# A change to a kernel

A Trainium2 kernel in Tile. Each change is traced through the code before it is run; then its result is given, and at the end why.

## The inputs

From the reference program:

~~~python
kernel_name = 'mk_seq_preln_d4_jaxref_r8_2dfd1f'
~~~

The reference program's inputs, by name, type and shape:

~~~text
L0_attn_x: float32 [4, 1024, 128]
L0_attn_Wq: float32 [128, 128]
L0_attn_Wk: float32 [128, 128]
L0_attn_Wv: float32 [128, 128]
L0_attn_Wb: float32 [128, 8]
L0_attn_ln_w: float32 [128]
L0_attn_ln_b: float32 [128]
L0_ffn_W1: float32 [128, 512]
L0_ffn_b1: float32 [512]
L0_ffn_quantum_phases: float32 [512]
L0_ffn_quantum_weights_real: float32 [512]
L0_ffn_quantum_weights_imag: float32 [512]
L0_ffn_W2: float32 [512, 128]
L0_ffn_b2: float32 [128]
L1_attn_W_Q: float32 [128, 128]
L1_attn_W_KV: float32 [128, 256]
L1_attn_W1: float32 [128, 128]
L1_attn_b1: float32 [128]
L1_attn_W2: float32 [128, 128]
L1_attn_b2: float32 [128]
L1_ffn_gate_w: float32 [128, 8]
L1_ffn_gate_b: float32 [8]
L1_ffn_expert_w: float32 [8, 128, 128]
L1_ffn_expert_b: float32 [8, 128]
L2_attn_Wq: float32 [128, 128]
L2_attn_bq: float32 [128]
L2_attn_Wk: float32 [128, 128]
L2_attn_bk: float32 [128]
L2_attn_Wv: float32 [128, 1024]
L2_attn_bv: float32 [1024]
L2_attn_gamma: float32 [128]
L2_attn_beta: float32 [128]
L2_ffn_W_r: float32 [128, 128]
L2_ffn_W_k: float32 [128, 128]
L2_ffn_W_v: float32 [128, 128]
L2_ffn_mu_r: float32 [128]
L2_ffn_mu_k: float32 [128]
L3_attn_q_w: float32 [128, 128]
L3_attn_k_w: float32 [128, 128]
L3_attn_v_w: float32 [128, 128]
L3_attn_out_w: float32 [128, 128]
L3_attn_out_b: float32 [128]
L3_ffn_w_gate: float32 [8, 128]
L3_ffn_w1: float32 [8, 128, 64]
L3_ffn_w2: float32 [8, 64, 128]
L3_ffn_w3: float32 [8, 128, 64]
L3_ffn_sw1: float32 [128, 128]
L3_ffn_sw2: float32 [128, 128]
L3_ffn_sw3: float32 [128, 128]
L3_ffn_expert_bias: float32 [8]
~~~

## The kernel

This version passes the check below. Parts that the changes do not touch are left out, as marked.

~~~python
import math
from contextlib import ExitStack
import concourse.bass as bass
import concourse.tile as tile
from concourse import mybir
from concourse._compat import with_exitstack
from concourse.masks import make_identity
F32 = mybir.dt.float32
AF = mybir.ActivationFunctionType
ALU = mybir.AluOpType
AX = mybir.AxisListType
PSUM = bass.MemoryType.PSUM
P = 128
NB, SEQ, D = 4, 1024, 128
TPB = SEQ // P
# ... lines 16 to 20 left out
class Net:
# ... lines 22 to 72 left out
    def layernorm(self, twice=None):
        tc = self.tc
        with tc.tile_pool(name="ln", bufs=2) as pool, tc.tile_pool(name="ln_ps", bufs=4, space=PSUM) as ps:
# ... lines 76 to 81 left out
    def ln_moments(self, pool, b, twice=None):
# ... lines 83 to 87 left out
        if twice is None:
# ... lines 89 to 141 left out
    def ln_scale(self, pool, ps, b, by, twice=None):
# ... lines 143 to 145 left out
        for n in range(TPB // 4):
# ... lines 147 to 151 left out
            if twice is not None:
# ... lines 153 to 170 left out
    def l0_attn(self):
        nc, tc = self.nc, self.tc
        wkvb, wq, ln_w, ln_b = self.l0
        H, HD, C = 8, 16, 32
        NS, LAG = SEQ // C, 15
# ... lines 176 to 178 left out
        with ExitStack() as c_:
            one = c_.enter_context(tc.tile_pool(name="dn1", bufs=1))
            two = c_.enter_context(tc.tile_pool(name="dn2", bufs=2))
            dram = c_.enter_context(tc.tile_pool(name="dnd", bufs=1, space=bass.MemoryType.DRAM))
            ld = dram.tile([NS, NB, H, C, C], F32, tag="ld", name="ld")
            td = dram.tile([NS, NB, H, C, C], F32, tag="td", name="td")
# ... lines 185 to 197 left out
            vk = one.tile([P, NS, H, 2 * HD], F32, tag="vk", name="vk")
            beta = one.tile([P, NS, H], F32, tag="beta", name="beta")
            rn = one.tile([P, NS, H], F32, tag="rn", name="rn")
# ... lines 201 to 209 left out
            above = one.tile([P, C, C], F32, tag="above", name="above")
# ... lines 211 to 245 left out
            psm = c_.enter_context(tc.tile_pool(name="dnm", bufs=2, space=PSUM))
            sp = psp.tile([P, 2, NB, 64], F32, tag="sp", name="sp")
            z = ups[0].rearrange("p a b -> p (a b)")
            def no_state():
                for g in range(2):
                    mm(
                        sp[:, g].rearrange("p a b -> p (a b)"), lhsT=z[:, 0:P], rhs=z, start=g == 0, stop=True,
                        skip_group_check=True,
                    )
# ... lines 255 to 267 left out
            def normalize(i):
                xns[i] = xn = two.tile([P, NB, D], F32, tag="xn", name="xn")
                for b in range(NB):
                    rows = self.x[:, b * TPB + i, :]
                    sl, bl = srs[:, b, i : i + 1], snm[:, b, i : i + 1]
                    if i < 2:
                        nc.scalar.activation(xn[:, b, :], rows, AF.Identity, bias=bl, scale=sl)
                    else:
                        nc.gpsimd.tensor_scalar(xn[:, b, :], rows, sl, bl, ALU.mult, ALU.add)
            def turn(i):
                xn = xns.pop(i)
                for b in range(NB):
                    nc.tensor.transpose(xp[:, b, :], xn[:, b, :], self.ident)
                nc.scalar.copy(
                    tok[:, 4 * i : 4 * i + 4].rearrange("p c (b t) -> p b c t", b=NB),
                    xp.rearrange("p b (c t) -> p b c t", c=4),
                )
# ... lines 285 to 289 left out
            def rest(i):
                vbs[i] = [psm.tile([P, 2, 136], F32, tag="sm", name="vp") for _ in range(2)]
                for j in range(4):
                    mm(vbs[i][j // 2][:, j % 2, :], lhsT=tok[:, 4 * i + j], rhs=wkvb[:, P:], start=True, stop=True)
            def project(i):
                keys(i)
                rest(i)
            def take_keys(i):
                c4 = slice(4 * i, 4 * i + 4)
                nc.scalar.copy(vk[:, c4, :, 0:HD], half(i).rearrange("p c (h d) -> p c h d", h=H))
                sqs[i] = sq = two.tile([P, 4, H, HD], F32, tag="on", name="sq", bufs=3)
                nc.gpsimd.tensor_mul(sq, vk[:, c4, :, 0:HD], vk[:, c4, :, 0:HD])
            def gate(i):
                sgs[i] = sg = two.tile([P, 1024], F32, tag="mt", name="sg")[:, 0 : 4 * 136].rearrange("p (c d) -> p c d", c=4)
                for k, vp in enumerate(vbs[i]):
                    nc.scalar.activation(sg[:, 2 * k : 2 * k + 2, :], vp, AF.Sigmoid)
            def strengths(i):
                nc.vector.tensor_copy(beta[:, 4 * i : 4 * i + 4, :], sgs[i][:, :, P:])
            def gated(i):
                vs[i] = v = two.tile([P, 4, D], F32, tag="on", name="v", bufs=3)
                for k, vp in enumerate(vbs.pop(i)):
                    own = slice(2 * k, 2 * k + 2)
                    nc.vector.tensor_mul(v[:, own, :], vp[:, :, 0:P], sgs[i][:, own, 0:P])
                    yield
                del sgs[i]
            def values(i):
                c4 = slice(4 * i, 4 * i + 4)
                nc.gpsimd.tensor_mul(
                    vk[:, c4, :, HD:], vs.pop(i).rearrange("p c (h d) -> p c h d", h=H),
                    beta[:, c4, :].unsqueeze(3).to_broadcast([P, 4, H, HD]),
                )
            def squares(i):
                nc.vector.tensor_reduce(rn[:, 4 * i : 4 * i + 4, :], sqs.pop(i), axis=AX.X, op=ALU.add)
            def roots(lo, hi):
                nc.scalar.activation(rn[:, lo:hi, :], rn[:, lo:hi, :], AF.Sqrt)
            def inverses(lo, hi):
                own = rn[:, lo:hi, :]
                nc.vector.tensor_scalar_max(own, own, 1e-12)
                nc.vector.reciprocal(own, own)
# ... lines 329 to 335 left out
            def flip(c):
# ... lines 337 to 345 left out
                yield
# ... lines 347 to 351 left out
            def gram(c):
                kt, bt = kT[c]
                sc = score(kt, bt, 0)
                yield
# ... lines 356 to 363 left out
            def solve(n, part):
# ... lines 365 to 368 left out
                for j in range(PARTS[part], PARTS[part + 1]):
                    yield
# ... lines 371 to 376 left out
                    yield
# ... lines 378 to 382 left out
            def by_turns(runs):
                while runs:
                    runs = [r for r in runs if next(r, self) is not self]
                    yield
# ... lines 387 to 402 left out
                wp = psm.tile([P, 2, P], F32, tag="sm", name="wp")
# ... lines 404 to 419 left out
                    upper.unsqueeze(1).unsqueeze(2).to_broadcast([P, 4, 2, P]),
                )
                del kT[c]
                return mt
            outs = {}
            def of(n):
                return self.x.rearrange("p (b t) d -> p t b d", b=NB)[:, n]
            def reload(n):
                o = two.tile([P, NB, D], F32, tag="on", name="on", bufs=3)
                nc.sync.dma_start(o, od[:, n * P : (n + 1) * P, :].rearrange("b p d -> p b d"))
                outs[n] = [o]
            def moments(n):
                o = outs[n][0]
                mv = two.tile([P, NB, 2], F32, tag="mv", name="mv", bufs=3)
                for b in range(NB):
                    st = two.tile([P, 6], F32, tag="st", name="st", bufs=4)
                    nc.vector.bn_stats(st, o[:, b, :])
                    nc.vector.bn_aggr(mv[:, b, :], st)
                outs[n].append(mv)
            def root(n):
                rs = two.tile([P, NB], F32, tag="rs", name="rs")
                nc.scalar.activation(rs, outs[n][1][:, :, 1], AF.Sqrt, bias=self.eps)
                outs[n].append(rs)
            def norm(n):
                o, mv, rs = outs.pop(n)
                nc.vector.reciprocal(rs, rs)
                for b in range(NB):
                    nc.vector.scalar_tensor_tensor(o[:, b, :], o[:, b, :], mv[:, b, 0:1], ln_w, ALU.subtract, ALU.mult)
                    xs = of(n)[:, b, :]
                    nc.vector.scalar_tensor_tensor(xs, o[:, b, :], rs[:, b : b + 1], xs, ALU.mult, ALU.add)
            def next_moments(n):
                for b in range(NB):
                    nc.vector.bn_stats(self.st0[:, b, n, :], of(n)[:, b, :])
            wus = {}
            def every(k):
                n = (slot - k) // 4
                return (n,) if (slot - k) % 4 == 0 and 0 <= n < NS // 4 else ()
            parts = {}
            for n in range(NS // 4):
                for i in range(8):
                    when = 4 * n - 10 + i
                    if n == 0:
                        when = -10 + i // 2
                    elif n == 1:
                        when = -6 + i
                    parts.setdefault(when, {}).setdefault(n, []).append(i)
            def several(n, own):
                for i in own:
                    yield from solve(n, i)
            def busy(n):
                for _ in range(n):
                    mm(wide[:, 0, 0:256], lhsT=z[:, 0:P], rhs=z, start=True, stop=True)
            def both(g):
                for _ in g:
                    pass
            busy(34)
            for b in range(NB):
                for i in range(TPB):
                    nc.vector.bn_stats(self.st0[:, b, i, :], self.x[:, b * TPB + i, :])
                    if (b, i) == (NB - 1, 1):
                        combine(0, 2)
                        normalize(0)
                        turn(0)
                        normalize(1)
                        project(0)
                        turn(1)
                        keys(1)
            take_keys(0)
            take_keys(1)
            combine(2, TPB)
            squares(0)
            squares(1)
            roots(0, 8)
            inverses(0, 8)
            gate(0)
            strengths(0)
            both(gated(0))
            first = [(flip(c), gram(c)) for c in range(4)]
            def go(c, k, end=False):
                if end:
# ... lines 500 to 578 stand in the diff
                ahead = []
# ... lines 580 to 588 stand in the diff
                    for g in range(2):
                        with_state(up, wus.pop(c) if g else wus[c], g)
                if 0 <= c + LAG + 1 < NS:
                    ahead.append(flip(c + LAG + 1))
                if 4 <= c + LAG < NS:
                    ahead.append(gram(c + LAG))
                for step in ahead[0:1]:
                    next(step)
                for step in ahead[1:]:
                    next(step)
                if run:
                    ux = two.tile([P, 2, NB, 64], F32, tag="ux", name="ux")
                    for b in range(NB):
                        nc.scalar.mul(ux[:, :, b, :], up, nbb[:, b : b + 1])
                for step in ahead[0:1]:
                    next(step, None)
                if run:
                    u = ups[c % 2]
# ... lines 607 to 617 stand in the diff
                    for g in range(2):
                        mm(
                            sp[:, g].rearrange("p a b -> p (a b)"),
                            lhsT=kns[c % len(kns)][:, 4 * g : 4 * g + 4, :].rearrange("p a b -> p (a b)"),
                            rhs=ux[:, g].rearrange("p a b -> p (a b)"), start=False, stop=True, skip_group_check=True,
                        )
                    if c + 1 < NS:
                        for j in range(4):
                            r, d = slice(32 * j, 32 * j + HD), slice(HD * j, HD * j + HD)
                            nc.scalar.copy(Ss[(c + 1) % 2][r, :, :, d], sp[r, :, :, d])
                new = apply(c + 1) if 0 <= c + 1 < NS else None
                if run:
                    oT = psm.tile([P, 2, P], F32, tag="sm", name="oT")
                    for g in range(2):
                        for j in range(4):
                            mm(
                                oT[32 * j : 32 * j + 32, g, :], lhsT=u[:, 4 * g + j, :], rhs=mt[:, 2 * j + g, :],
                                start=True, stop=True,
                            )
                    ot = two.tile([P, 2, P], F32, tag="ot", name="ot")
                    nc.scalar.copy(ot, oT)
                if new is not None:
                    wus[c + 1] = wu = two.tile([P, 2, P], F32, tag="wu", name="wu")
                    nc.scalar.copy(wu, new)
                if 0 <= c + 2 < NS:
                    late[c + 2] = attend(c + 2)
                for g in range(2):
                    for i in every(g - 4):
                        query(i, g)
                if run:
                    op = psm.tile([P, 2, 64], F32, tag="sm", name="op")
                    for g in range(2):
                        with_state(op, qs[c // 4][:, c % 4], g, g == 0)
                    for g in range(2):
                        mm(
                            op[:, g, :], lhsT=ot[:, g, :], rhs=pick.rearrange("p j v -> p (j v)"),
                            start=False, stop=True, skip_group_check=True,
                        )
                    o = two.tile([P, D], F32, tag="o", name="o")
                    nc.scalar.copy(o, op.rearrange("p g d -> p (g d)"))
                    nc.sync.dma_start(od[:, c * C : (c + 1) * C, :], o)
                if 0 <= slot < TPB:
                    nc.gpsimd.tensor_add(of(slot), of(slot), ln_b.unsqueeze(1).to_broadcast([P, NB, D]))
                if slot in reloads:
                    reload(reloads.index(slot))
                if slot - 1 in reloads:
                    moments(reloads.index(slot - 1))
                if slot - 2 in reloads:
                    norm(reloads.index(slot - 2))
                if slot - 3 in reloads:
                    next_moments(reloads.index(slot - 3))
    def l0_ffn_load(self):
        W2 = self.w["L0_ffn_W2"]
        self.f0 = dict(
            W1=self.mat("L0_ffn_W1"),
            W2=self.load("L0_ffn_W2", W2.rearrange("(c p) d -> p c d", p=P), [P, 4, D]),
            b1=self.mat("L0_ffn_b1"), th=self.mat("L0_ffn_quantum_phases"),
            wr=self.mat("L0_ffn_quantum_weights_real"), wi=self.mat("L0_ffn_quantum_weights_imag"),
            b2=self.spread("L0_ffn_b2"),
        )
    def turns(self, pool, r, shape):
        nc = self.nc
        n = pool.tile(shape, F32, tag="rnd", name="rnd")
        nc.vector.tensor_scalar(n, r, MAGIC, MAGIC, ALU.add, ALU.subtract)
        nc.vector.tensor_sub(r, r, n)
    def l0_ffn(self, behind):
        nc, tc, f = self.nc, self.tc, self.f0
        NF = 4
        INV = 1.0 / (2.0 * math.pi)
        TWO_PI = 6.283185
        with ExitStack() as c_:
            ln = c_.enter_context(tc.tile_pool(name="f0l", bufs=2))
            few = c_.enter_context(tc.tile_pool(name="f0m", bufs=4))
            lps = c_.enter_context(tc.tile_pool(name="f0q", bufs=2, space=PSUM))
            two = c_.enter_context(tc.tile_pool(name="f0", bufs=3))
            one = c_.enter_context(tc.tile_pool(name="f0c", bufs=1))
            ph = c_.enter_context(tc.tile_pool(name="f0h", bufs=3, space=PSUM))
            po = c_.enter_context(tc.tile_pool(name="f0o", bufs=2, space=PSUM))
            pk = c_.enter_context(tc.tile_pool(name="f0k", bufs=1, space=PSUM))
            ang = one.tile([P, 3, NF], F32, tag="ang", name="ang")
# ... lines 698 to 764 left out
    def l1_attn(self):
# ... lines 766 to 769 left out
        with ExitStack() as c_:
# ... lines 771 to 775 left out
            def project(bs, few, ln, lps, ps):
                by = self.ln_roots(few, bs)
                if bs[0] == 0:
                    self.l1_mask(ln, mask)
                for b, m in zip(bs, by):
                    self.ln_scale(ln, lps, b, m)
                    for s in range(0, SEQ, 512):
                        for dst, cols in ((kT, slice(0, 128)), (vT, slice(128, 256))):
                            pp = ps.tile([P, 512], F32, tag="pp" if ps.name == "f0k" else "hp", name="pp")
                            nc.tensor.matmul(
                                pp, lhsT=wkv[:, cols], rhs=self.tok(b * TPB + s // P, 512), start=True, stop=True
                            )
                            at = dst[:, s // CH : (s + 512) // CH, b, :]
                            px = pp.rearrange("p (c t) -> p c t", t=CH)
                            if dst is kT:
                                nc.vector.tensor_copy(at, px)
                            else:
                                nc.scalar.copy(at, px)
            self.l0_ffn(project)
# ... lines 795 to 798 left out
        with tc.tile_pool(name="l1o", bufs=2) as two, tc.tile_pool(name="l1q", bufs=2, space=PSUM) as ps:
# ... lines 800 to 836 left out
    def l1_rounds(self, keep, kT, vT, mask):
# ... lines 838 to 846 left out
        with ExitStack() as c_:
# ... lines 848 to 855 left out
            both = one.tile([P, 2], F32, tag="both", name="both")
            nc.vector.memset(both[:, 0:1], 1.0)
            nc.vector.memset(both[:, 1:2], 0.5)
# ... lines 859 to 873 left out
                    self.all = two.tile([P, ITERS + 2, 2, P], F32, tag="all", name="all", bufs=3)
# ... lines 875 to 974 left out
            for c in range(NC):
# ... lines 976 to 1027 left out
                mm(ub, lhsT=q.dh, rhs=both, start=True, stop=True)
# ... lines 1029 to 1124 left out
    def gates(self, pool, psum, w, bias, t0=0, n=NT):
# ... lines 1126 to 1130 left out
        if bias is None:
# ... lines 1132 to 1143 left out
    def l1_ffn(self):
# ... lines 1145 to 1147 left out
        with ExitStack() as c:
            ln = c.enter_context(tc.tile_pool(name="f1l", bufs=2))
            lps = c.enter_context(tc.tile_pool(name="f1q", bufs=2, space=PSUM))
# ... lines 1151 to 1156 left out
            ps = c.enter_context(tc.tile_pool(name="f1p", bufs=2, space=PSUM))
# ... lines 1158 to 1162 left out
                sm = one.tile([P, TPB], F32, tag="sm", name="sm")
# ... lines 1164 to 1216 left out
    def attentions(self):
# ... lines 1218 to 1221 left out
        LAG = 11
# ... lines 1223 to 1231 left out
        with ExitStack() as c:
# ... lines 1233 to 1241 left out
            vp = sm.tile([P, P], F32, tag="sm", name="vp")
# ... lines 1243 to 1254 left out
            cp = sm.tile([P, 1], F32, tag="sm", name="cp")
# ... lines 1256 to 1281 left out
            state = [dict(q=qring[m % 3], k=kring[m % 3]) for m in range(M)]
            batch = [dict() for _ in range(2 * NB)]
            for m, st in enumerate(state):
                L = st["L"] = two_ if m < three.first else three
                st["b"], st["g"] = divmod(m - L.first, L.G)
                st["n"] = st["b"] + (NB if L is three else 0)
# ... lines 1288 to 1290 left out
            def pair(name):
                return [pap.tile([P, 512], F32, tag="pa", name=name) for _ in range(2)]
# ... lines 1293 to 1304 left out
            def value(n):
# ... lines 1306 to 1312 left out
                if L is three:
# ... lines 1314 to 1323 left out
            def project(n, name):
                ba = batch[n]
                L, b = ba["L"], ba["b"]
                w_, col_ = (L.wk, L.kcol) if name == "k" else (L.wq, L.qcol)
                ba[name] = t = wide(name)
                pp = pair("pp")
                for i in range(2):
                    nc.tensor.matmul(pp[i], lhsT=w_, rhs=self.tok(b * TPB + 4 * i, 512), start=True, stop=True)
                lo, hi = halves(t)
                if col_ is None:
                    nc.scalar.copy(lo, pp[0])
                    nc.vector.tensor_copy(hi, pp[1])
                else:
                    nc.scalar.activation(lo, pp[0], AF.Identity, bias=col_)
                    if n < 2:
                        nc.scalar.activation(hi, pp[1], AF.Identity, bias=col_)
                    else:
                        nc.vector.tensor_scalar_add(hi, pp[1], col_)
# ... lines 1342 to 1363 left out
            def negate(m, h):
                st = state[m]
                bm, nm = st["bm"][h], nms[h]
                if st["L"] is two_:
# ... lines 1368 to 1395 left out
            def scan(m, turn, hp):
                st = state[m]
                i, n = turn // 2, turn % 2
# ... lines 1399 to 1410 left out
            def block_maxima(st, out, n, ps):
                if st["L"] is three and n == 1:
# ... lines 1413 to 1417 left out
            def scan_alone(m, turn):
                st = state[m]
                i, n = turn // 2, turn % 2
                bm = maxima(m)
                banks = [bank() for _ in range(4)] if n else pair("pa") + pair("pa")
# ... lines 1423 to 1430 left out
            def weigh(m, turn, js, banks):
                st = state[m]
                n, kc = turn // TPB, turn % TPB
                es = st.setdefault("es", {})
                if turn not in es:
                    es[turn] = two.tile([P, 4, 512], F32, tag="es", name="es", bufs=3)
                for j, pb in zip(js, banks):
# ... lines 1438 to 1442 left out
                def exps():
                    for j, pb in zip(js, banks):
                        nc.scalar.activation(es[turn][:, j, :], pb, AF.Exp, scale=st["L"].scale)
                return exps
            def bank(name="pb"):
                return sm.tile([P, 512], F32, tag="sm", name=name)
            def gather(m, turn, alone):
                st = state[m]
                g, H = st["g"], st["L"].H
                n, kc = turn // TPB, turn % TPB
                if turn == 0:
                    st["oT"] = two.tile([P, SEQ], F32, tag="oT", name="oT")
                es, po = st["es"].pop(turn), bank("po")
# ... lines 1456 to 1473 left out
            def at(turn, rnd, what, *args):
                jobs.setdefault((turn, rnd), []).append((what, args))
# ... lines 1476 to 1484 left out
            def heads(n):
# ... lines 1486 to 1497 left out
                def turn():
                    ov = o.rearrange("p (s r) -> p r s", r=8)
                    tp = turned("tp2", lambda r: ov[:, r, :])
                    ob = wide("w0").rearrange("p (h r d) -> p h r d", h=H, r=8)
                    for i in range(2):
                        own = slice(4 * i, 4 * i + 4)
                        nc.vector.tensor_mul(
                            ob.rearrange("p h r d -> p r h d")[:, own], tp[i].rearrange("p (r h d) -> p r h d", r=4, h=H),
                            rec[:, own].unsqueeze(3).to_broadcast([P, 4, H, HD]),
                        )
                    nc.gpsimd.tensor_add(xs, xs, ob.rearrange("p h r d -> p h (r d)"))
                return weights, turn
            def mixed_heads(n):
# ... lines 1511 to 1526 left out
                def turn():
                    tp = turned("tp2", lambda i: o[:, i * P : i * P + P])
                    for i, s in enumerate(four):
                        nc.vector.tensor_mul(
                            att[:, s].rearrange("p i (h d) -> p i h d", h=H), tp[i].rearrange("p (i h d) -> p i h d", i=4, h=H),
                            rec[:, s].unsqueeze(3).to_broadcast([P, 4, H, HD]),
                        )
# ... lines 1534 to 1541 left out
                return weights, turn, back, out
# ... lines 1543 to 1605 left out
            def receptance(key):
                rp = products("rp", lambda i: key["mr"][:, i * P : i * P + P], wr)
                key["r"] = wide("w3")
                for r, p in zip(halves(key["r"]), rp):
# ... lines 1610 to 1618 left out
            def squares(key, half):
                s = slice(512 * half, 512 * half + 512)
                nc.gpsimd.tensor_mul(key["ka"][:, s], key["ka"][:, s], key["ka"][:, s])
            def values(key):
                vp = products("vp", lambda i: key["ka"][:, i * P : i * P + P], wh)
                for r, p in zip(halves(key["r"]), vp):
                    nc.vector.scalar_tensor_tensor(r, r, 1.0, p, ALU.add, ALU.mult)
# ... lines 1626 to 1630 left out
            def finish(n):
                for i, step in enumerate((heads if n < NB else mixed_heads)(n)):
                    at(batch[n]["last"] + LAG + 21 + 2 * i, 1, step)
            for n in range(2 * NB):
                L, t = batch[n]["L"], batch[n]["first"] * TURNS
                batch[n]["last"] = u = t + (L.G - 1) * TURNS
                if 0 < n < 2 * NB - 1:
                    at(u + 4, 1, project, n + 1, "k")
                    at(u + 7, 1, project, n + 1, "q")
                if n != 1:
                    at(t + 4, 1, value, n)
                at(u + LAG + TURNS + 2, 1, finish, n)
                if n < NB:
# ... lines 1644 to 1655 left out
                    at(f + 26, 1, squares, key[1], 0)
                    at(f + 26, 1, squares, key[1], 1)
                    at(f + 28, 1, values, key[1])
# ... lines 1659 to 1682 left out
            for name in ("k", "q"):
                project(0, name)
                spread(0, name)
            for i, (what, args) in enumerate(((project, (1, "k")), (project, (1, "q")), (value, (1,)))):
# ... lines 1687 to 1692 left out
            def roots():
                by.extend(self.ln_roots(two, range(NB - 1)))
# ... lines 1695 to 1702 left out
            at(ends + 1, 1, roots)
# ... lines 1704 to 1734 left out
    def l2_attn_load(self):
        self.a2 = dict(
# ... lines 1737 to 1745 left out
    def l3_attn_load(self):
        self.a3 = dict(
# ... lines 1748 to 1750 left out
    def l3_ffn_load(self):
# ... lines 1752 to 1755 left out
        self.f3 = dict(
            gate=self.mat("L3_ffn_w_gateT"), w13=w13,
# ... lines 1758 to 1773 left out
    def l3_ffn(self):
# ... lines 1775 to 1777 left out
        with ExitStack() as c:
            one = c.enter_context(tc.tile_pool(name="f3c", bufs=1))
            two = c.enter_context(tc.tile_pool(name="f3", bufs=2))
            ps = c.enter_context(tc.tile_pool(name="f3p", bufs=2, space=PSUM))
# ... lines 1782 to 1798 left out
            score = self.gates(one, ps, f["gate"], None)
# ... lines 1800 to 1922 left out
def kernel(**inputs):
    import numpy as np
    import concourse.bacc as bacc
    from concourse.bass_utils import run_bass_kernel_spmd
    laid = dict(inputs)
# ... lines 1928 to 1948 left out
~~~

## The check

Each version is built for the chip and then run in the instruction-level simulator with its race detector on. The run must end, and the outputs must be finite and agree with the reference within bounds. A version can fail by a data race, a semaphore race, a deadlock, NaN or inf, wrong values, a read of memory that it has not written, or a refusal by the build. The simulator fills memory that was never written with NaN and refuses most reads of bytes that still belong to an earlier tile. Tile gives a tile its slot at its first write; tiles of one tag take their slots in the order in which the code first writes them, while other ready work may be reordered; a deadlock over slots is found when the kernel is built.

## Change 1, to the kernel above

~~~diff
--- before.py
+++ after.py
@@ -500,79 +500,79 @@
                     next(first[c][k], None)
                 else:
                     next(first[c][k])
+            def enter(i):
+                turn(i)
+                project(i)
+            def leave(i):
+                take_keys(i)
+                gate(i)
+                strengths(i)
+                both(gated(i))
+                squares(i)
             go(0, 0)
             go(0, 0, True)
             go(1, 0)
             go(0, 1)
+            rest(1)
             go(1, 0, True)
-            go(0, 1, True)
-            rest(1)
             gate(1)
             strengths(1)
             both(gated(1))
+            go(0, 1, True)
+            normalize(2)
             go(2, 0)
             go(1, 1)
+            normalize(3)
+            enter(2)
             go(2, 0, True)
             go(1, 1, True)
+            leave(2)
             go(3, 0)
-            values(0)
             go(2, 1)
-            normalize(2)
+            normalize(4)
+            enter(3)
             go(3, 0, True)
             go(2, 1, True)
+            leave(3)
+            values(0)
+            normalize(5)
             go(3, 1)
-            values(1)
-            turn(2)
-            project(2)
+            enter(4)
             go(3, 1, True)
-            normalize(3)
-            projects = dict(zip((-11, -9, -7, -5, -3), range(3, TPB)))
-            takes = dict(zip((-12, -10, -8, -6, -4, -2), range(2, TPB)))
-            norms = {-9: (8, 16), -1: (16, NS)}
-            def finish(i):
-                if i is None:
-                    return
-                yield
-                strengths(i)
-                yield
-                yield from gated(i)
-                yield
-                squares(i)
+            leave(4)
+            normalize(6)
+            enter(5)
+            leave(5)
+            normalize(7)
+            enter(6)
+            leave(6)
+            enter(7)
+            leave(7)
+            roots(8, NS)
+            inverses(8, NS)
+            no_state()
             def cuts():
                 runs = [several(n, parts[slot][n]) for n in sorted(parts.get(slot, ()))]
-                for _ in by_turns(runs + [finish(takes.get(slot - 1))]):
+                for _ in by_turns(runs):
                     pass
             for slot in range(3 - LAG, -2):
                 c = slot
                 cuts()
-                if slot in norms:
-                    roots(*norms[slot])
-                    inverses(*norms[slot])
                 f, g = flip(c + LAG + 1), gram(c + LAG) if c + LAG > 3 else None
-                if slot in projects:
-                    turn(projects[slot])
                 if g:
                     next(g)
                 next(f)
                 if g:
                     next(g, None)
                 next(f, None)
-                if slot - 1 in takes:
-                    values(takes[slot - 1])
-                if slot in takes:
-                    take_keys(takes[slot])
-                    gate(takes[slot])
-                if slot in projects:
-                    project(projects[slot])
-                if slot + 1 in projects and slot > -12:
-                    normalize(projects[slot + 1])
-                if slot == -10:
+                if slot + 13 < TPB:
+                    values(slot + 13)
+                if slot == -8:
                     masks()
                 for g in range(2):
                     for i in every(g - 4):
                         query(i, g)
             reloads = [NS - TPB - 1 + i for i in range(TPB - 1)] + [NS]
-            no_state()
             for slot in range(-2, NS + 4):
                 c = slot
                 run = 0 <= c < NS
@@ -580,9 +580,6 @@
                 if 0 <= c + 2 < NS:
                     fetch(c + 2)
                 cuts()
-                if slot in norms:
-                    roots(*norms[slot])
-                    inverses(*norms[slot])
                 if run:
                     mt = late.pop(c)
                     up = psm.tile([P, 2, 64], F32, tag="sm", name="up")
@@ -607,11 +604,6 @@
                     nc.scalar.mul(u[:, :, 0:HD], heads(up.rearrange("p g d -> p (g d)")), -1.0)
                 for step in ahead[1:]:
                     next(step, None)
-                if slot - 1 in takes:
-                    values(takes[slot - 1])
-                if slot in takes:
-                    take_keys(takes[slot])
-                    gate(takes[slot])
                 if slot - 2 in reloads:
                     root(reloads.index(slot - 2))
                 if run:
~~~

### Trace

1. The hunks in order.
- Hunk 1a adds `enter(i)` (turn, project) and `leave(i)` (take_keys, gate, strengths, gated, squares). It moves `rest(1)`, gate(1), strengths(1) and gated(1) ahead of `go(0, 1, True)`. It touches tags "sm", "mt", "on" and "xn".
- With hunk 1b, normalize(2..7), enter(2..7) and leave(2..7) all stand ahead of the slot loop. `values(0)` goes after leave(3).
- Hunk 1c replaces the `norms` calls by `roots(8, NS)` and `inverses(8, NS)`, and moves `no_state()` ahead of the loop.
- Hunk 1d drops `finish` from `cuts`, and drops the `takes`, `projects` and `norms` uses. It adds `values(slot + 13)` under `slot + 13 < TPB`, and moves `masks()` from slot -10 to -8.
- Hunks 2 and 3 drop the matching blocks in the loop from -2.

2. Names and coverage. LAG is 15, so the first loop is range(-12, -2), slots -12 to -3. `values(slot + 13)` gives 1 at -12, 2 at -11, and so on to 7 at -6; at -5 the test 8 < 8 fails. With values(0) that makes 0..7, each once, and `vs.pop(i)` finds its entry because gated(0..7) all ran before the loop. The remaining hunks hold no further use of `takes`, `projects`, `norms` or `finish`. Inside `cuts`, `by_turns(runs)` still takes a list. No name is left undefined in the printed lines.

3. Does any reader of the value half of `vk` now come too early? flip(4) is at slot -12 (c + 16 = 4) and precedes values(1) in the code. The body of `flip` is left out. In the passing code, however, go(0, 0), go(0, 0, True), go(0, 1) and go(0, 1, True) all precede values(0), so for chunk 0 neither generator needs the values of its own chunk. `apply(c + 1)` first runs at c = -1, slot -1, after values(7) at -6. No early reader appears.

4. Does `rn` hold inverses before its readers? The old code rooted 8..16 at -9 and 16..32 at -1. Now squares(2..7) fill rn[:, 8:32], then `roots(8, NS)` and `inverses(8, NS)` run once each, with no overlap with roots(0, 8). flip(8) is at slot -8, later. Each element is rooted once and inverted once. This is sound.

5. The "xn" ring, two slots. xn0 and xn1 are consumed by turn(0) and turn(1). xn2 and xn3 are written; turn(2) frees xn2 before xn4; turn(3) frees xn3 before xn5; turn(4) precedes xn6; turn(5) precedes xn7. enter(6) and enter(7) pop the last two. At most two are live in code order. normalize(2) reads `srs` and `snm`, which combine(2, TPB) has prepared earlier. It runs on GpSimd from SBUF operands, a legal place.

6. The "sm" PSUM tag, two slots. `rest(i)` takes both. For i = 1, rest(1) follows gated(0), which read vp0. For i = 2..7, gated(i) inside leave(i) ends the readers before rest(i+1). Can an open gram hold a slot that vp needs? Tiles of gram are in left-out lines, but the old code ran project(2) between go(3, 1) and go(3, 1, True), the same nesting. If a score tile holds one slot, the gram's remainder does not read vp and can run as ready work. The printed lines show no cycle here.

7. The "mt" tag for `sg`, two slots: sg0, sg1, sg2 and so on. sg2 needs sg0, which gated(0) has finished with; sg4 needs sg2, finished by gated(2). `mt` tiles of attend come later. Each 1024-column slot covers 4*136 = 544 columns.

8. The "on" tag, `bufs=3`, is the tight one. First writes in code order are sq0, sq1, v0, v1, sq2, v2, sq3, v3, sq4, v4, up to v7. sq0 and sq1 go through squares(0) and squares(1) before v0. Then v0, v1 and sq2 fill three slots. v2 needs one. The code's next release is squares(2), which sits after gated(2) in `leave`, and values(0) is later still. In plain code order this would stop.

9. Is step 8 a cycle? squares(2) reads only sq2 and writes rn[:, 8:12]; it depends on nothing that v2 produces. As ready work it can be placed ahead of the blocked multiply, and sq2's slot goes to v2. Then v0, v1 and v2 are live and sq3 is blocked. values(0) needs v0 and beta[:, 0:4], both written, and writes vk[:, 0:4, :, HD:]. It too is ready. sq3 gets v0's slot, squares(3) frees it, and v3 takes it.

10. The next trip: v1, v2 and v3 are live and sq4 waits. values(1) stands at slot -12, after leave(7) in the code. It needs v1 and beta[:, 4:8], and writes vk[:, 4:8, :, HD:]. beta writes of strengths(4..7) cover 16..32, disjoint. Earlier vk writes of take_keys(4..7) cover other chunks. values(1) is ready, so sq4 takes v1's slot. sq5 waits for values(2), sq6 for values(3), sq7 for values(4). Each has operands already made, so each can be advanced. After the loop's values(5..7) the ring is empty for `reload`.

11. A possible edge back: flip(4) precedes values(1) and reads chunk 4 of `vk`, the value half that values(1) writes included. So values(1) waits for flip(4). flip(4) needs rn[4], which inverses(0, 8) wrote, and keys from take_keys(1). Its PSUM tag is in left-out lines; if it were "sm", it would queue behind vp7 and close a cycle. The printed lines do not show that.

12. `no_state()` earlier. It writes `sp` from z = ups[0], zero until u at c = 0. It now precedes slots -12 to -3. Do flip, gram, query or cuts write that bank? All of them also ran after the old place of no_state without spoiling the state, and turn(7), the last step that transposes into `sp`, is ahead of the new place. The `has_written` bits of sp's bank therefore stay set for the later `start=False` sums. The Trainium skill (PSUM) says a first matmul clears only its own bank's bits in the quadrants written, and live tiles do not share a bank.

13. `masks()` at -8: its body is left out. attend(c + 2) first runs at slot -2, after it. Whether a solve part at -9 or -8 uses a mask is not printed. Part 0 at -10 ran before the old masks() as well.

14. Weighing. Coverage, indices, rn, xn, sm and mt close. The riskiest new access is the first write of v2 and then of sq4 in the three-slot "on" ring. Code order overcommits it, and it is closed by `values` and `squares` being ready work independent of the blocked tiles. A slot deadlock at build is the main remaining danger, ahead of wrong values through masks. The forecast is a pass, with moderate confidence.

Verdict before the run: it passes the check (chance of passing: 62 in 100).

### Result

The version deadlocked.

~~~text
DeadlockException: Deadlock detected!
Tile v_425 (needed by I-426, InstTensorTensor from kernel.py::312) is waiting for a slot of tag 'on' of pool 'dn2' (bufs=3); all of that tag's slots are held by sq_419, v_316, v_359.
Tile vp_458 (needed by I-460, InstMatmult from kernel.py::293) is waiting for a slot of tag 'sm' of pool 'dnm' (bufs=2); all of that tag's slots are held by vp_402, vp_403.
If the tiles on a line above must be live at the same time, raise bufs= for their tag or give some of them another tag.
  line 1937, in kernel: with tile.TileContext(nc) as tc:
~~~

## Trying a fix

Step 8 found it: v_425 is v2, blocked on `on` by sq_419 (sq2), v_316 (v0) and v_359 (v1). The ready-work rescue in step 9 did not happen. On the `sm` line, vp_458 of `rest(3)` only waits behind the unfinished `gated(2)`, which still reads vp_402 and vp_403.

~~~diff
--- before.py
+++ after.py
@@ -505,4 +505,5 @@
                 project(i)
             def leave(i):
+                values(i - 2)
                 take_keys(i)
                 gate(i)
@@ -535,5 +536,4 @@
             go(2, 1, True)
             leave(3)
-            values(0)
             normalize(5)
             go(3, 1)
@@ -566,6 +566,6 @@
                     next(g, None)
                 next(f, None)
-                if slot + 13 < TPB:
-                    values(slot + 13)
+                if slot + 18 < TPB:
+                    values(slot + 18)
                 if slot == -8:
                     masks()
~~~

`values(i - 2)` now releases one product before `sq` of `i` is written, so v of `i - 1`, sq and v of `i` fill three slots in code order. Calls 0 to 5 stand in `leave`; slots -12 and -11 make 6 and 7, so each runs once, before `apply(0)`. The `sm` wait should end with it. The later `masks()` remains the risk. Chance of passing: 77 in 100.

The patched version passed the check.

The patched version passes, so the slot order now closes and no second fault shows. It was not run on a chip. The patch cures the fault for the check: each release stands ahead of the write that needs it. It gives up a little of the placement: `values(1)` to `values(5)` leave the slot loop for `leave`, and only 6 and 7 stay there. The forecast's risk, `masks()`, rested on unprinted lines.

## Why change 1 failed

The rule comes from the check's terms and from the kernel: tiles of one tag are first written in code order, and other ready work may be reordered, but this part of the kernel stands under `tc.manual_schedule()`, where each engine issues its instructions in the order written, so `squares(2)` stays behind the multiply that waits for a slot. A ring does not depend on reordering where each release stands in the code before the write that needs the slot. Before the change `values(0)` and `values(1)` stood ahead of `take_keys(2)`, and `values(takes[slot - 1])` then freed each v before the next `take_keys`.

On a chip. The build stops while the instructions are being ordered, so no program exists and nothing reaches a chip.

The trace in hindsight. Step 9 went wrong. It claimed that `squares(2)` "can be placed ahead of the blocked multiply". The check says that other ready work may be reordered, but under `tc.manual_schedule()` each engine keeps the written order, and `squares(2)` is written behind the multiply on the same engine. Step 10 built on that for sq4 to sq7, and step 14 called the ring "closed by `values` and `squares` being ready work". Comparing where `values` stood before and after the change would have shown what was lost.

Step 6 took `gated(i)` as ending the readers of vp before `rest(i+1)`. That holds only if v of `i` gets its slot, which ties the "sm" ring to the "on" ring. Its "the same nesting" is also too broad: `enter(4)` stands as `project(2)` did, between `go(3, 1)` and `go(3, 1, True)`, but `enter(2)` and `enter(3)` stand with a `flip` and a `gram` both open. The patched version keeps that order and passes. The masks question of step 13 did not turn into a fault: the patched version keeps `masks()` at slot -8 and passes.

To carry over. When a change hoists producers ahead of their consumers, list the first writes and last reads of each shared tag in code order. Under `tc.manual_schedule()`, where the live count exceeds `bufs` and every release stands later, do not count on reordering to free a slot.
